# A change to a kernel

A Trainium2 kernel in raw Bass. Each change is traced through the code before it is run; then its result is given, and at the end why.

## The inputs

From the reference program:

~~~python
kernel_name = 'mk_early_fusion_embed_d1_tok_img1024_r4_f5883f'
~~~

The reference program's inputs, by name, type and shape:

~~~text
x: float32 [8, 64, 256, 4]
x_txt: int32 [8, 77]
itok_BS_0_4096: int32 [8, 77]
fside_BS_delta_x1: float32 [8, 77]
fside_BS_delta_x2: float32 [8, 77]
fside_BS_delta_y1: float32 [8, 77]
fside_BS_delta_y2: float32 [8, 77]
L0_tok_Wq_w: float32 [64, 64]
L0_tok_Wq_b: float32 [64]
L0_tok_Wk_w: float32 [64, 64]
L0_tok_Wk_b: float32 [64]
L0_tok_Wv_w: float32 [64, 64]
L0_tok_Wv_b: float32 [64]
L0_tok_w_bias: float32 [256, 256]
L0_tok_out_w: float32 [256, 256]
L0_tok_out_b: float32 [256]
L0_tok_ln_g: float32 [256]
L0_tok_ln_b: float32 [256]
L0_tok_local_mask: bool [256, 256]
L0_txt_loc_embeds: float32 [4097, 256]
L0_attn_ln1_g: float32 [2, 256]
L0_attn_ln1_b: float32 [2, 256]
L0_attn_wq: float32 [2, 256, 1024]
L0_attn_wk: float32 [2, 256, 1024]
L0_attn_wv: float32 [2, 256, 1024]
L0_attn_mem_k: float32 [2, 16, 32, 64]
L0_attn_mem_v: float32 [2, 16, 32, 64]
L0_attn_pre_proj: float32 [2, 16, 16]
L0_attn_post_proj: float32 [2, 16, 16]
L0_attn_wo: float32 [2, 1024, 256]
L0_attn_bo: float32 [2, 256]
L0_attn_ln2_g: float32 [2, 256]
L0_attn_ln2_b: float32 [2, 256]
L0_attn_w1: float32 [2, 256, 1024]
L0_attn_b1: float32 [2, 1024]
L0_attn_w2: float32 [2, 1024, 256]
L0_attn_b2: float32 [2, 256]
L0_ffn_gate_w: float32 [256, 32]
L0_ffn_shared_gate_w: float32 [256, 512]
L0_ffn_shared_up_w: float32 [256, 512]
L0_ffn_shared_down_w: float32 [512, 256]
L0_ffn_routed_gate_w: float32 [32, 256, 512]
L0_ffn_routed_up_w: float32 [32, 256, 512]
L0_ffn_routed_down_w: float32 [32, 512, 256]
~~~

## The kernel

This version passes the check below. Parts that the changes do not touch are left out, as marked.

~~~python
from contextlib import ExitStack
import numpy as np
import concourse.bass as bass
from concourse import mybir
F32 = mybir.dt.float32
I32 = mybir.dt.int32
U32 = mybir.dt.uint32
U8 = mybir.dt.uint8
ALU = mybir.AluOpType
ACT = mybir.ActivationFunctionType
AX = mybir.AxisListType
B, F, L, HD, D = 8, 64, 256, 4, 256
S_TXT = 77
SEQ = L + S_TXT
H, DH, MEM = 16, 64, 32
KEYS = SEQ + MEM
TILE0 = (0, 96, 224)
TILE_N = (96, 128, 109)
ROWS = 8
BLOCKS = -(-SEQ // ROWS)
GROUP0 = (0, 12, 28, BLOCKS)
FULL_ROWS = MEM // ROWS
EXPERTS, HID = 32, 512
SLOT_TILES = EXPERTS + (B * SEQ - EXPERTS) // 128
BIG = 3.4028234663852886e38
EPS = 1e-5
def all_rows(vector, rows):
    return bass.AP(vector.tensor, vector.offset, [[0, rows], [1, vector.shape[-1]]])
def block_width(n):
    return min(MEM + ROWS * (n + 1), KEYS)
def tile_of(n):
    return sum(n >= g for g in GROUP0[1:3])
def layer_norm_stats(dve, stats, moments, source):
    dve.bn_stats(stats, source)
    dve.drain()
    return dve.bn_aggr(moments, stats)
def tokens_stage(nc, a, c, state_h, state_x):
    with ExitStack() as ctx:
# ... lines 39 to 45 stand in the diff
        ew = sb("ew", [128, 2, L])
        mask8 = sb("mask8", [128, 2, L // 4], I32)
        maskf = sb("maskf", [128, 2, L])
        w_out = sb("w_out", [128, 2, D])
        gain = sb("gain", [128, D])
        shift = sb("shift", [128, D])
        ekv = sb("ekv", [128, 2, 2, D])
        e_q = sb("e_q", [128, 2, L])
        dq = sb("dq", [128, 2, L])
        rq = sb("rq", [128, 2, L])
        y_t = sb("y_t", [128, 2, L])
        stats = sb("stats", [128, 6])
        mom = sb("mom", [128, 2])
        rstd = sb("rstd", [128, 1])
        half = sb("half", [128, 1])
        xn = sb("xn", [128, D])
        xg = sb("xg", [128, D])
        ids = sb("ids", [S_TXT, B, 2], I32)
        idf = sb("idf", [S_TXT, B, 2])
        pad = sb("pad", [S_TXT, B, 2])
        idx = sb("idx", [S_TXT, B, 2], U32)
        fr = sb("fr", [S_TXT, 4, B])
        w4 = sb("w4", [S_TXT, 4, B])
        emb = sb("emb", [S_TXT, 2, D])
        mixed = sb("mixed", [S_TXT, D])
        p_kv = ps("p_kv", [128, 2, HD, 2, 64])
        p_q = ps("p_q", [128, 2, L])
        p_num = ps("p_num", [128, 2, L])
# ... lines 74 to 80 stand in the diff
        ek_done = sem("t_ek_done")
        eq_done = sem("t_eq_done")
        ekv_done = sem("t_ekv_done")
        nd_full = sem("t_nd_full")
        y_done = sem("t_y_done")
        h_full = sem("t_h_full")
        mom_done = sem("t_mom_done")
        rstd_done = sem("t_rstd_done")
        gathered = sem("t_gathered")
        text_done = sem("t_text_done")
        text_moved = sem("t_text_moved")
# ... lines 92 to 99 stand in the diff
                loads = [(w_q[:, :], a["Wq"]), (w_kv[:, :], a["Wkv"]), (id_b[:, :, :], a["id_b"]),
                         (ew[:, :, :], a["w_bias_t"].rearrange("(s p) t -> p s t", p=128)),
                         (mask8[:, :, :], a["mask_t"].rearrange("(s p) t -> p s t", p=128)),
                         (w_out[:, :, :], a["out_w"].rearrange("(c p) n -> p c n", p=128)),
# ... lines 104 to 118 stand in the diff
                pool.memset(half[:, :], -0.5)
                pool.drain()
                pool.wait_ge(idx_done, 1)
                for b in range(B):
                    if b:
                        pool.wait_ge(text_done, b)
                    for j in range(2):
                        pool.indirect_dma_start(emb[:, j, :], None, a["embeds"],
                                                bass.IndirectOffsetOnAxis(ap=idx[:, b, j:j + 1], axis=0)).then_inc(gathered, 16)
                    for k, n in enumerate((96, 96, 128, 128, 32)):
                        pool.wait_ge(mom_done, 5 * b + k + 1)
                        pool.tensor_scalar(rstd[0:n, :], mom[0:n, 1:2], EPS, None, ALU.add)
                        pool.drain()
                        pool.tensor_tensor(rstd[0:n, :], rstd[0:n, :], half[0:n, :], ALU.pow).then_inc(rstd_done, 1)
            @block.tensor
# ... lines 134 to 150 stand in the diff
                            for s in range(2):
# ... lines 152 to 174 stand in the diff
                dve.wait_ge(loaded, 16 * NLOAD)
                dve.tensor_copy(maskf[:, :, :], mask8[:, :, :].bitcast(U8))
                dve.tensor_copy(idf[:, :, :], ids[:, :, :]).then_inc(chain, 2)
                dve.drain()
                dve.tensor_tensor(ew[:, :, :], ew[:, :, :], maskf[:, :, :], ALU.mult).then_inc(chain, 1)
                dve.tensor_scalar(pad[:, :, :], idf[:, :, :], -1.0, 4097.0, ALU.is_equal, ALU.mult)
                dve.drain()
                dve.tensor_tensor(idx[:, :, :], idf[:, :, :], pad[:, :, :], ALU.add).then_inc(idx_done, 1)
# ... lines 183 to 188 stand in the diff
                    for s in range(2):
                        last = dve.tensor_tensor(ekv[:, s, 0, :].rearrange("p (h d) -> p h d", h=HD), p_kv[:, s, :, 1, :],
# ... lines 191 to 197 stand in the diff
                    dve.drain()
                    dve.tensor_tensor(y_t[:, :, :], p_num[:, :, :], rq[:, :, :], ALU.mult).then_inc(y_done, 1)
                    dve.wait_ge(gathered, 32 * b + 32)
                    dve.tensor_scalar(mixed[:, :], emb[:, 0, :], w4[:, 0, bass.ds(b, 1)], None, ALU.mult)
                    for k in range(1, 4):
                        dve.drain()
                        last = dve.scalar_tensor_tensor(mixed[:, :], emb[:, 1, :], w4[:, k, bass.ds(b, 1)], mixed[:, :], ALU.mult, ALU.add)
                    last.then_inc(text_done, 1)
                    k = 0
                    for g, n in enumerate((96, 128, 32)):
                        dve.drain()
                        dve.wait_ge(h_full, 3 * b + g + 1)
                        layer_norm_stats(dve, stats[0:n, :], mom[0:n, :], p_h[0:n, g, 0:D]).then_inc(mom_done, 1)
                        k += 1
                        dve.wait_ge(rstd_done, 5 * b + k)
                        dve.tensor_scalar(xn[0:n, :], p_h[0:n, g, 0:D], mom[0:n, 0:1], rstd[0:n, :], ALU.subtract, ALU.mult)
                        dve.drain()
                        dve.tensor_tensor(xg[0:n, :], xn[0:n, :], gain[0:n, :], ALU.mult)
                        dve.drain()
                        if g == 2:
                            dve.tensor_tensor(state_h[0:n, b, g, :], xg[0:n, :], shift[0:n, :], ALU.add)
                            dve.drain()
                            dve.wait_ge(text_moved, 16 * b + 16)
                            break
                        dve.tensor_tensor(state_h[0:n, b, g, :], xg[0:n, :], shift[0:n, :], ALU.add)
                        dve.drain()
                        layer_norm_stats(dve, stats[0:n, :], mom[0:n, :], state_h[0:n, b, g, :]).then_inc(mom_done, 1)
                        k += 1
                        dve.wait_ge(rstd_done, 5 * b + k)
                        dve.tensor_scalar(state_x[0:n, b, g, :], state_h[0:n, b, g, :], mom[0:n, 0:1], rstd[0:n, :],
                                          ALU.subtract, ALU.mult)
                        dve.drain()
                    n = TILE_N[2]
                    dve.tensor_scalar(xn[0:n, :], state_h[0:n, b, 2, :], 1.0, None, ALU.mult)
                    dve.drain()
                    layer_norm_stats(dve, stats[0:n, :], mom[0:n, :], xn[0:n, :])
                    dve.drain()
                    dve.tensor_copy(c["mom_last"][0:n, b, :], mom[0:n, :])
                    dve.drain().then_inc(b_done, 1)
        last_done = sem("t_last_done")
        with nc.Block() as block:
            rs = sb("rs_last", [128, B])
            mh = sb("mh_last", [128, B])
            n = TILE_N[2]
            @block.gpsimd
            def _(pool):
                pool.memset(mh[:, :], -0.5)
                pool.tensor_scalar(rs[0:n, :], c["mom_last"][0:n, :, 1], EPS, None, ALU.add)
                pool.drain()
                pool.tensor_tensor(rs[0:n, :], rs[0:n, :], mh[0:n, :], ALU.pow).then_inc(last_done, 1)
            @block.vector
            def _(dve):
                dve.wait_ge(last_done, 1)
                for b in range(B):
                    dve.tensor_scalar(state_x[0:n, b, 2, :], state_h[0:n, b, 2, :], c["mom_last"][0:n, b, 0:1], rs[0:n, b:b + 1],
                                      ALU.subtract, ALU.mult)
PAIRS = BLOCKS // 2
RING = 3
AHEAD = 3
PARTS = {"T": 2, "K": 8, "V": 2, "Q": 8, "PV": 8, "WO": 1, "T2": 2, "F1": 8, "F2": 1}
THIS, NEXT, LAST = range(3)
def body_plan():
    items = [[] for _ in range(PAIRS)]
    def pieces(kind, g, who=THIS):
        return [(kind, g, p, who) for p in range(PARTS[kind])]
    def stats(g, who, second):
# ... lines 264 to 271 stand in the diff
    items[7] += add(2, LAST, 1) + pieces("PV", 0)
    items[8] += pieces("K", 2)
    items[9] += add(0, THIS, 0) + stats(0, THIS, 1)
    items[10] += pieces("Q", 2) + pieces("T2", 0)
    items[11] += pieces("F1", 0)
    items[12] += add(0, THIS, 1)
# ... lines 278 to 288 stand in the diff
    opening = [x for x in sum(items, []) if x[3] == NEXT]
    ending = [x for x in sum(items, []) if x[3] == LAST]
    body = sum(items, [])
    def numbered(order, kinds):
        return {x: i for i, x in enumerate(x for x in order if x[0] in kinds)}
    place, place0, place9 = [numbered(x, PARTS) for x in (body, opening, ending)]
    ln_no, ln_no0, ln_no9 = [numbered(x, ("LN",)) for x in (body, opening, ending)]
    x_no, x_no9 = numbered(body, ("X",)), numbered(ending, ("X",))
    N_PIECES, N_LN, N_X = len(place), len(ln_no), len(x_no)
    PIECES0, LN0 = len(place0), len(ln_no0)
    assert N_PIECES % 2 == 0 and PIECES0 % 2 == 0 and PAIRS % RING == 0
    tails = [p for p in range(PAIRS) if block_width(2 * p) < 128 * (tile_of(2 * p) + 1)]
    with ExitStack() as ctx:
        sb = lambda n, s, d=F32: ctx.enter_context(nc.sbuf_tensor(n, s, d))
        ps = lambda n, s, d=F32: ctx.enter_context(nc.psum_tensor(n, s, d))
        sem = lambda n: ctx.enter_context(nc.semaphore(n))
        ident = c["ident"]
        wqkv = sb("wqkv", [128, 2, 3, 1024])
        wo = sb("wo", [128, 8, D])
        w1 = sb("w1", [128, 2, 1024])
        w2 = sb("w2", [128, 8, D])
        mem_v = sb("mem_v", [MEM, 1024])
        mem_k = sb("mem_k", [128, 2, 8, MEM])
        rows1 = sb("rows1", [1, 2, D])
        ones1 = sb("ones1", [1, 128])
        gb1 = sb("gb1", [128, 2, 2])
        gb2 = sb("gb2", [128, 2, 2])
        b1 = sb("b1", [128, 8])
        mixb = sb("mixb", [128, 2, 2, H])
        eye8 = sb("eye8", [128, ROWS])
        diag = sb("diag", [128, ROWS])
        mixes = sb("mixes", [128, 2, 2, H, ROWS])
        pre_mix = sb("pre_mix", [128, 128])
        post_mix = sb("post_mix", [128, 128])
        k_t = sb("k_t", [128, 8, KEYS])
        v = sb("v", [128, 3, 1024])
        q_bd = sb("q_bd", [128, 16, 8, 32])
        xn = sb("xn_a", [128, D])
        xn_t = sb("xn_t", [128, 2, MEM + 336])
        xn2_t = sb("xn2_t", [128, 2, 128])
        dots = sb("dots", [128, 2, KEYS])
        mixed = sb("mixed_a", [128, 2 * RING, KEYS])
        work = sb("work", [128, 2, KEYS])
        vals = sb("vals", [128, 2 * RING, 8, 8])
        nmax = sb("nmax", [128, 2 * RING])
        rsum = sb("rsum", [128, 2 * RING])
        rinv = sb("rinv", [128, 2 * RING])
        kept = sb("kept", [128, 2, KEYS])
        prob = sb("prob", [128, 2 * RING, 384])
        post = sb("post", [128, 2 * RING, 128])
        attn_t = sb("attn_t", [128, 4, H, 128])
        wide_t = sb("wide_t", [128, 8, 128])
        delta = sb("delta", [128, D])
        junk = sb("junk_a", [128, D])
        s1 = sb("s1", [128, 1])
        s2 = sb("s2", [128, 1])
        nmean = sb("nmean", [128, 1])
        var = sb("var", [128, 1])
        rstd = sb("rstd_a", [128, 1])
        nmr = sb("nmr", [128, 1])
        half, eps, minus, per, nper, carry_p, carry_a, carry_b, carry_v = [sb(k, [128, 1]) for k in (
            "half_a", "eps_a", "minus_a", "per_a", "nper_a", "carry_p", "carry_a", "carry_b", "carry_v")]
        zeros = sb("zeros_a", [128, 384])
        p_dots = ps("p_dots", [128, 2, 512])
        p_mix = ps("p_mix", [128, 2, 512])
        p_post = ps("p_post", [128, 2, 512])
        p_any = ps("p_any", [128, 2, 512])
        w_a, w_b, s_c, s_set, s_mixes = sem("a_weights_a"), sem("a_weights_b"), sem("a_consts"), sem("a_set"), sem("a_mixes")
        dots_full, dots_out, mix_full, mix_out, max_ready, nmax_ready, exp_ready, prob_ready, post_scaled, post_full, attn_out = [
            sem("a_" + k) for k in ("dots_full", "dots_out", "mix_full", "mix_out", "max_ready", "nmax_ready", "exp_ready",
                                    "prob_ready", "post_scaled", "post_full", "attn_out")]
        mask_ready, threshold_ready, selected, premix_ready = [
            sem("a_" + k) for k in ("mask_ready", "threshold_ready", "selected", "premix_ready")]
        piece_full, piece_out, x_added = sem("a_piece_full"), sem("a_piece_out"), sem("a_x_added")
        s1_ready, mean_ready, s2_ready, rstd_ready, xn_ready = [sem("a_" + k) for k in ("s1", "mean", "s2", "rstd", "xn")]
        NA, NB = 5, 6
        def counts(it):
            return (it * PAIRS + AHEAD, it * N_PIECES + PIECES0, it * N_LN + LN0, it * N_X + 1)
        def out_count(mode, it, x):
            if mode == "opening":
                return place0[x] + 1
            return counts(it)[1] + (place if mode == "body" else place9)[x] + 1
        def pipeline(mode, engine, start, middle, item):
# ... lines 372 to 379 left out
            else:
                for s in range(PAIRS):
                    if s:
                        start(s)
                    for x in items[s]:
# ... lines 385 to 389 left out
        def run(engine, program):
            program("opening", 0)
            with engine.Fori(0, 2 * B) as it:
# ... lines 393 to 401 left out
        with nc.Block() as block:
            @block.sync
            def _(sp):
                for dst, src in ((eye8[:, :], a["eye8"]), (diag[:, :], a["diag"]), (ones1[:, :], a["ones"][:, 0:128]),
                                 (mem_k[:, :, :, :], a["mem_k"])):
                    sp.dma_start(dst, src).then_inc(s_c, 16)
                for l in range(2):
                    for j, name in enumerate(("pre", "post")):
                        m = a[name][l]
                        src = bass.AP(m.tensor, m.offset, [[H, H], [0, ROWS], [1, H]])
                        sp.dma_start(mixb[:, l, j, :], src).then_inc(s_c, 16)
                def load_a(l):
                    for dst, src in ((wqkv[:, :, 1, :], a["wk"][l].rearrange("(c p) n -> p c n", p=128)),
# ... lines 415 to 417 left out
                        sp.dma_start(dst, src).then_inc(w_a, 16)
                def load_b(l):
                    for dst, src in ((wo[:, :, :], a["wo"][l].rearrange("(c p) n -> p c n", p=128)),
# ... lines 421 to 423 left out
                        sp.dma_start(dst, src).then_inc(w_b, 16)
                load_a(0)
                load_b(0)
                sp.wait_ge(piece_out, counts(B - 1)[1] + place[("V", 1, 1, THIS)] + 1)
                load_a(1)
                sp.wait_ge(piece_out, counts(B)[1] + place[("F2", 2, 0, LAST)] + 1)
                load_b(1)
            @block.gpsimd
            def _(pool):
# ... lines 433 to 437 left out
                for q in (nmax_ready, mask_ready, prob_ready):
                    pool.sem_inc(q, AHEAD)
                pool.sem_inc(x_added, 1)
                pool.drain().then_inc(s_set, 1)
                def program(mode, it):
# ... lines 443 to 447 left out
                    def select(p):
# ... lines 449 to 456 left out
                        for n in (2 * p, 2 * p + 1):
                            r6, w = n % (2 * RING), block_width(n)
                            pool.tensor_tensor(kept[:, n % 2, 0:w], kept[:, n % 2, 0:w], mixed[:, r6, 0:w], ALU.add)
# ... lines 460 to 465 left out
                    def start(s):
# ... lines 467 to 480 left out
                        if p >= 0:
                            pool.wait_ge(mix_out, pairs + p + 1)
                            for n in (2 * p, 2 * p + 1):
                                d0, w = MEM + ROWS * (n % BLOCKS), block_width(n % BLOCKS)
                                m = mixed[:, n % (2 * RING), d0:w]
                                pool.tensor_tensor(m, m, diag[:, 0:w - d0], ALU.add)
# ... lines 487 to 489 left out
                    def item(x):
                        kind, g, p, who = x
                        n = TILE_N[g]
                        if kind == "X":
# ... lines 494 to 496 left out
                            pool.tensor_tensor(h, h, delta[0:n, :], ALU.add)
                            pool.drain().then_inc(x_added, 1)
                        elif kind == "LN":
# ... lines 500 to 505 left out
                            pool.tensor_tensor(rstd[0:n, :], var[0:n, :], eps[0:n, :], ALU.add)
# ... lines 507 to 515 left out
            def _(pe):
                pe.sem_inc(dots_full, AHEAD)
                pe.sem_inc(mix_full, AHEAD)
                pe.sem_inc(post_full, AHEAD)
                pe.wait_ge(s_c, 16 * 8)
                pe.wait_ge(s_set, 1)
                def program(mode, it):
# ... lines 523 to 531 left out
                    def start(s):
# ... lines 533 to 544 left out
                        if mode == "opening" and p == 0:
                            out(("Q", 0, 7, NEXT))
                        if mode == "body" and p == PAIRS:
                            out(("Q", 0, 7, NEXT))
                        if mode == "body" and 2 * p in GROUP0[1:3]:
                            out(("Q", tile_of(2 * p), 7, THIS))
# ... lines 551 to 566 left out
                    def item(x):
# ... lines 568 to 571 left out
                        n, t0 = TILE_N[g], TILE0[g]
# ... lines 573 to 575 left out
                        if kind in ("T", "T2"):
                            if p == 0:
                                if who == NEXT and mode == "body":
                                    pe.wait_ge(w_a, layer_next * (16 * NA) + 16 * NA)
                                pe.wait_ge(xn_ready, lns + lno[("LN", g, 0 if kind == "T" else 1, who)] + 1)
                            last = pe.transpose(bank[:, 0:n], xn[0:n, 128 * p:128 * p + 128], ident[0:n, 0:n])
                        elif kind == "K":
                            if p == 0 and ("T", g, 1, who) in where:
                                out(("T", g, 1, who))
                            for j in range(2):
                                last = pe.matmul(bank[:, 0:n], wqkv[:, j, 1, 128 * p:128 * p + 128], xn_t[:, j, MEM + t0:MEM + t0 + n],
                                                 start=(j == 0), stop=(j == 1))
                        elif kind == "V":
# ... lines 589 to 592 left out
                            if g == 0:
                                last = pe.matmul(bank[0:m, :], ident[0:MEM, 0:128], mem_v[:, 512 * p:512 * p + 512], start=False, stop=True)
                        elif kind == "Q":
                            m = 8 * (-(-n // 8))
                            for j in range(2):
                                last = pe.matmul(bank[:, 0:m], wqkv[:, j, 0, 128 * p:128 * p + 128], xn_t[:, j, MEM + t0:MEM + t0 + m],
                                                 start=(j == 0), stop=(j == 1))
                        elif kind == "PV":
                            if p == 0 and who == LAST:
# ... lines 602 to 611 left out
                        elif kind in ("WO", "F2"):
                            if kind == "WO":
                                src, w, r = wide_t, wo, 0
                                out(("PV", g, 7, who))
                                if mode == "body" and who == THIS and g == 0:
                                    pe.wait_ge(w_b, (it // B) * (16 * NB) + 16 * NB)
                                if who == LAST:
                                    pe.wait_ge(w_b, 16 * NB)
                            else:
                                src, w, r = wide_t, w2, 1
                                out(("F1", g, 7, who))
# ... lines 623 to 625 left out
                        elif kind == "F1":
                            if p == 0:
                                out(("T2", g, 1, who))
# ... lines 629 to 634 left out
            def _(act):
                for q in (dots_out, mix_out, exp_ready, post_scaled, attn_out):
                    act.sem_inc(q, AHEAD)
                act.wait_ge(s_set, 1)
                act.wait_ge(s_mixes, 1)
                def program(mode, it):
# ... lines 641 to 691 left out
                    def item(x):
                        kind, g, p, who = x
                        n, t0 = TILE_N[g], TILE0[g]
                        rows = state_x[0:n, slot[who], g, :]
                        if kind == "MK":
# ... lines 697 to 701 left out
                        if kind == "PM":
# ... lines 703 to 728 left out
                        if kind == "T":
                            last = act.activation(xn_t[:, p, MEM + t0:MEM + t0 + n], bank[:, 0:n], ACT.Identity,
                                                  scale=gb1[:, p, 0:1], bias=gb1[:, p, 1:2])
                        elif kind == "T2":
                            last = act.activation(xn2_t[:, p, 0:n], bank[:, 0:n], ACT.Identity, scale=gb2[:, p, 0:1], bias=gb2[:, p, 1:2])
                        elif kind == "K":
                            last = act.activation(k_t[:, p, MEM + t0:MEM + t0 + n], bank[:, 0:n], ACT.Copy)
# ... lines 736 to 738 left out
                        elif kind == "Q":
# ... lines 740 to 744 left out
                        elif kind == "PV":
                            last = act.activation(wide_t[:, p, 0:n], bank[:, 0:n], ACT.Copy)
                        elif kind == "F1":
# ... lines 748 to 755 left out
            def _(dve):
                for q in (max_ready, threshold_ready):
                    dve.sem_inc(q, AHEAD)
# ... lines 759 to 789 left out
def router_stage(nc, a, c, state_h, state_x, m):
    with ExitStack() as ctx:
        sb = lambda n, s, d=F32: ctx.enter_context(nc.sbuf_tensor(n, s, d))
        ps = lambda n, s, d=F32: ctx.enter_context(nc.psum_tensor(n, s, d))
        sem = lambda n: ctx.enter_context(nc.semaphore(n))
        ident = c["ident"]
# ... lines 796 to 817 left out
        stats = sb("stats_m", [128, 6])
# ... lines 819 to 831 left out
        before = sb("before", [128, EXPERTS])
# ... lines 833 to 854 left out
        def over_tiles(engine, first, tile, following):
# ... lines 856 to 860 left out
            with engine.Fori(0, B - 1) as b:
                entry(b, False)
            entry(B - 1, True)
        with nc.Block() as block:
            @block.sync
            def _(sp):
                for dst, src in ((gate[:, :, :], a["gate_w"].rearrange("(c p) n -> p c n", p=128)),
# ... lines 868 to 871 left out
                                 (ones_r[:, :], a["ones"][:, 0:128]), (ones_c[:, :], a["ones_c"])):
                    sp.dma_start(dst, src).then_inc(loaded, 16)
                sp.wait_ge(ready, 1)
                for k in range(ZC):
                    n = SLOT_TILES // ZC
                    sp.dma_start(m["xs"][128 * n * k:128 * n * (k + 1), :].rearrange("(t p) n -> p t n", p=128),
                                 zero[:, :].unsqueeze(1).broadcast_to([128, n, D])).then_inc(zeroed, 16)
                sp.wait_ge(zeroed, 16 * ZC)
            @block.gpsimd
            def _(pool):
# ... lines 882 to 889 left out
                with pool.Fori(0, B) as b:
                    t0 = pool.snap(b * 3)
                    for g in range(3):
                        n = TILE_N[g]
                        pool.wait_ge(mom_ready, t0 + g + 1)
                        pool.tensor_tensor(rstd[0:n, :], mom[0:n, 1:2], eps[0:n, :], ALU.add)
# ... lines 896 to 906 left out
            def _(pe):
                pe.wait_ge(loaded, 16 * NL)
                pe.wait_ge(ready, 1)
                def transpose(b, g):
                    n, t = TILE_N[g], b * 3 + g
                    pe.wait_ge(xn_ready, t + 1)
                    for j in range(2):
                        last = pe.transpose(p_t[:, j, 0:n], xn[0:n, 128 * j:128 * j + 128], ident[0:n, 0:n])
# ... lines 915 to 941 left out
                pe.matmul(p_l2[0:1, 0:SLOT_TILES], e_col[0:SLOT_TILES, :],
                          ident[0:SLOT_TILES, 0:SLOT_TILES], start=True, stop=True).then_inc(row_full, 1)
# ... lines 944 to 958 left out
            def _(dve):
                dve.wait_ge(loaded, 16 * NL)
                dve.wait_ge(ready, 1)
                def normalise(b, g):
                    n, t = TILE_N[g], b * 3 + g
                    h, x = state_h[0:n, b, g, :], state_x[0:n, b, g, :]
                    dve.tensor_tensor(h, h, x, ALU.add)
                    dve.drain()
                    layer_norm_stats(dve, stats[0:n, :], mom[0:n, :], h).then_inc(mom_ready, 1)
                    dve.wait_ge(rstd_ready, t + 1)
                    dve.tensor_scalar(xn[0:n, :], h, mom[0:n, 0:1], rstd[0:n, :], ALU.subtract, ALU.mult).then_inc(xn_ready, 1)
                def tile(b, g, ahead):
# ... lines 971 to 985 left out
                    dve.tensor_scalar(d_s[0:n, :], e_s[0:n, :], 1.0, None, ALU.add)
# ... lines 987 to 995 left out
                    dve.tensor_tensor(run[:, :], run[:, :], p_c[0:1, :], ALU.add)
                    dve.drain()
                    dve.tensor_reduce(rank[0:n, bass.ds(t, 1)], junk[0:n, :], AX.X, ALU.add)
                    dve.wait_ge(y_full, t + 1)
                    dve.tensor_tensor(h, h, p_y[0:n, :], ALU.add)
                    dve.drain()
                over_tiles(dve, normalise, tile, normalise)
                dve.tensor_scalar(tiles_i[:, :], run[:, :], 127.0, None, ALU.add)
# ... lines 1004 to 1008 left out
                dve.tensor_tensor_scan(bounds[:, 0, :], ones_e[:, :], tiles_f[:, :], 0.0, ALU.mult, ALU.add)
# ... lines 1010 to 1017 left out
                dve.tensor_reduce(slot_f[:, :], spread[:, :, :], AX.X, ALU.add)
                dve.tensor_reduce(e_col[:, :], before[:, :], AX.X, ALU.add)
                dve.drain()
                dve.tensor_scalar(e_col[:, :], e_col[:, :], EXPERTS - 1.0, None, ALU.min).then_inc(col_ready, 1)
                dve.tensor_tensor(m["slot"][:, :], slot_f[:, :], rank[:, :], ALU.add).then_inc(slots_ready, 1)
                dve.wait_ge(row_full, 1)
                dve.tensor_copy(m["experts"][:, :], p_l2[0:1, 0:SLOT_TILES])
def experts_stage(nc, a, c, m):
# ... lines 1026 to 1028 left out
    with ExitStack() as ctx:
        sb = lambda n, s, d=F32: ctx.enter_context(nc.sbuf_tensor(n, s, d))
        ps = lambda n, s, d=F32: ctx.enter_context(nc.psum_tensor(n, s, d))
        sem = lambda n: ctx.enter_context(nc.semaphore(n))
        ident = c["ident"]
# ... lines 1034 to 1053 left out
        with nc.Block() as block:
            @block.sync
            def _(sp):
                def load(i, k):
                    t, u = number(i, k), k % RING
                    e = sp.value_load(m["experts"][0:1, bass.ds(t, 1)], min_val=0, max_val=EXPERTS - 1)
                    sp.dma_start(xs[:, u, :], m["xs"].rearrange("(t p) n -> t p n", p=128)[t]).then_inc(in_x[u], 16)
                    sp.dma_start(wg[:, u, :, :], a["rg"][e].rearrange("(c p) n -> p c n", p=128)).then_inc(in_w[u], 16)
                    sp.dma_start(wu[:, u, :, :], a["ru"][e].rearrange("(c p) n -> p c n", p=128)).then_inc(in_w[u], 16)
                    sp.dma_start(wd[:, u, :, :], a["rd"][e].rearrange("(c p) n -> p c n", p=128)).then_inc(in_w[u], 16)
                def store(i, k):
                    sp.wait_ge(y_out, number(i, k) + 3)
                    sp.dma_start(m["ys"].rearrange("(t p) n -> t p n", p=128)[number(i, k)], y[:, k % 2, :]).then_inc(stored[k % 2], 16)
                for k in range(RING):
                    load(0, k)
                with sp.Fori(0, LOOPS) as i:
                    for k in range(RING):
                        sp.wait_ge(y_full, number(i, k) + 1)
# ... lines 1072 to 1075 left out
                for u in range(2):
                    sp.wait_ge(stored[u], 16 * (SLOT_TILES // 2) + 16)
            @block.tensor
            def _(pe):
                def transpose(i, k):
                    u = k % RING
                    pe.wait_ge(in_x[u], round_of(i, k) * 16 + 16)
                    for j in range(2):
                        last = pe.transpose(p_t[:, 0, j, :], xs[:, u, 128 * j:128 * j + 128], ident[:, :])
# ... lines 1085 to 1109 left out
                with pe.Fori(0, LOOPS) as i:
# ... lines 1111 to 1118 left out
            def _(act):
# ... lines 1120 to 1126 left out
                with act.Fori(0, LOOPS) as i:
# ... lines 1128 to 1135 left out
            def _(dve):
                dve.sem_inc(y_out, 2)
                for u in range(2):
                    dve.sem_inc(stored[u], 16)
# ... lines 1140 to 1147 left out
                with dve.Fori(0, LOOPS) as i:
# ... lines 1149 to 1155 left out
def combine_stage(nc, out, state_h, m):
    RING = 6
    with ExitStack() as ctx:
        sem = lambda n: ctx.enter_context(nc.semaphore(n))
# ... lines 1160 to 1162 left out
        with nc.Block() as block:
# ... lines 1164 to 1172 left out
            def _(dve):
                for t, (b, g) in enumerate(tiles):
                    n = TILE_N[g]
                    dve.wait_ge(fetched[t % RING], 16 * (t // RING + 1))
                    dve.tensor_tensor(state_h[0:n, b, g, :], state_h[0:n, b, g, :], got[0:n, t % RING, :], ALU.add).then_inc(added, 1)
            @block.sync
            def _(sp):
                for t, (b, g) in enumerate(tiles):
                    sp.wait_ge(added, t + 1)
                    sp.dma_start(out[b, TILE0[g]:TILE0[g] + TILE_N[g], :], state_h[0:TILE_N[g], b, g, :]).then_inc(stored, 16)
                sp.wait_ge(stored, 16 * len(tiles))
def move_rows(nc, state_h, h_rows, back):
    with nc.semaphore("moved_in" if back else "moved_out") as moved, nc.Block() as block:
        @block.sync
        def _(sp):
            for g, n in enumerate(TILE_N):
                pair = (state_h[0:n, :, g, :], h_rows[g, 0:n])
                sp.dma_start(*(pair if back else pair[::-1])).then_inc(moved, 16)
            sp.wait_ge(moved, 48)
def build(nc, a, out):
    with ExitStack() as ctx:
        sb = lambda n, s, d=F32: ctx.enter_context(nc.sbuf_tensor(n, s, d))
        state_x = sb("state_x", [128, B + 1, 3, D])
        c = {"ident": sb("ident", [128, 128]), "mom_last": sb("mom_last", [128, B, 2])}
# ... lines 1197 to 1209 left out
def kernel(**x):
    import concourse.bacc as _bacc
    from concourse.bass_utils import run_bass_kernel_spmd as _run
    t = {k: np.asarray(v) for k, v in x.items()}
# ... lines 1214 to 1220 left out
    arrays = {
        "x": t["x"], "ids": np.stack([t["x_txt"], t["itok_BS_0_4096"]], 0).transpose(2, 1, 0),
        "fractions": np.stack([t["fside_BS_delta_" + k] for k in ("x1", "x2", "y1", "y2")], 0).transpose(2, 0, 1),
        "Wq": cat([tok("Wq_w").T, row(tok("Wq_b"))]),
        "Wkv": cat([cat([tok("Wk_w").T, row(tok("Wk_b"))]), cat([tok("Wv_w").T, row(tok("Wv_b"))])], 1),
        "id_b": cat([np.broadcast_to(eye[:64, None, :64], (64, HD, 64)), tok("out_b").reshape(1, HD, 64)]),
        "w_bias_t": tok("w_bias").T, "mask_t": np.ascontiguousarray(tok("local_mask").T).view(np.int32),
# ... lines 1228 to 1236 left out
        "ident": eye, "ones": np.ones((1, L * HD), np.float32), "ones_c": np.ones((128, 1), np.float32),
        "eye8": eye[:ROWS, :ROWS][i8],
        "diag": np.where(np.arange(ROWS)[None, :] <= i8[:, None], np.float32(0), np.float32(-BIG / 2)),
        "tri": np.triu(np.ones((128, 128), np.float32), 1),
# ... lines 1241 to 1244 left out
    arrays = {k: np.ascontiguousarray(v) for k, v in arrays.items()}
    a = {k: nc.dram_tensor("in_" + k, v.shape, mybir.dt.from_np(v.dtype), kind="ExternalInput").ap() for k, v in arrays.items()}
    out = nc.dram_tensor("out_0", (B, SEQ, D), F32, kind="ExternalOutput").ap()
    build(nc, a, out)
    r = _run(nc, [{"in_" + k: v for k, v in arrays.items()}], core_ids=[0])
    return r.results[0]["out_0"]
~~~

## The check

Each version is built for the chip and then run in the instruction-level simulator with its race detector on. The run must end, and the outputs must be finite and agree with the reference within bounds. A version can fail by a data race, a semaphore race, a deadlock, NaN or inf, wrong values, a read of memory that it has not written, or a refusal by the build. The simulator fills memory that was never written with NaN and refuses most reads of bytes that still belong to an earlier tile. The race detector takes semaphore waits and drains, with what follows from them, as order. Queue order serves between TensorE's matmuls and transposes, except in the row-tile case below; on another engine it does not order a compute instruction's write after an earlier compute instruction's read, whatever the distance. It also counts as data races, when nothing orders them, two engines on one PSUM bank and 32-partition quadrant, reads included; two matmuls from different row tiles of one tiling mode into one bank and quadrant; and two Pool instructions in which different Q7 cores both read or both write the same 16 partitions, the cores being counted from each operand's start partition. A wait on an engine's compute instruction covers its earlier compute instructions. Most reads of SBUF or PSUM bytes last written under another tensor's name are refused, padding included.

## Change 1, to the kernel above

~~~diff
--- before.py
+++ after.py
@@ -39,7 +39,7 @@
         sb = lambda n, s, d=F32: ctx.enter_context(nc.sbuf_tensor(n, s, d))
         ps = lambda n, s, d=F32: ctx.enter_context(nc.psum_tensor(n, s, d))
         sem = lambda n: ctx.enter_context(nc.semaphore(n))
-        xa = sb("xa", [65, L * HD])
+        xa = sb("xa", [65, 2, L * HD])
         w_q = sb("w_q", [65, 64])
         w_kv = sb("w_kv", [65, 128])
         id_b = sb("id_b", [65, HD, 64])
@@ -74,7 +74,7 @@
         p_den = ps("p_den", [128, 2, L])
         p_h = ps("p_h", [128, 3, 512])
         loaded = sem("t_loaded")
-        x_in = sem("t_x_in")
+        x_in = [sem("t_x_in0"), sem("t_x_in1")]
         ready = sem("t_ready")
         kv_full = sem("t_kv_full")
         q_full = sem("t_q_full")
@@ -92,8 +92,8 @@
         b_done = sem("t_b_done")
         idx_done = sem("t_idx_done")
         chain = sem("t_chain")
-        NLOAD = 12
-        xv = xa[:, :].rearrange("c (l h) -> c h l", h=HD)
+        NLOAD = 13
+        xv = [xa[:, u, :].rearrange("c (l h) -> c h l", h=HD) for u in range(2)]
         with nc.Block() as block:
             @block.sync
             def _(sp):
@@ -104,15 +104,25 @@
                          (gain[:, :], all_rows(a["ln_g"], 128)),
                          (shift[:, :], all_rows(a["ln_b"], 128)),
                          (ids[:, :, :], a["ids"]), (fr[:, :, :], a["fractions"]),
-                         (c["ident"][:, :], a["ident"]), (xa[64:65, :], a["ones"])]
+                         (c["ident"][:, :], a["ident"]), (xa[64:65, 0, :], a["ones"]), (xa[64:65, 1, :], a["ones"])]
                 assert len(loads) == NLOAD
                 for dst, src in loads:
                     sp.dma_start(dst, src).then_inc(loaded, 16)
-                with sp.Fori(0, B) as b:
-                    sp.wait_ge(b_done, b + 1)
-                    sp.dma_start(xa[0:64, :], a["x"][b].rearrange("c l h -> c (l h)")).then_inc(x_in, 16)
+                def load_x(b, u):
+                    sp.dma_start(xa[0:64, u, :], a["x"][b].rearrange("c l h -> c (l h)")).then_inc(x_in[u], 16)
+                def move_text(b):
                     sp.wait_ge(text_done, b + 1)
                     sp.dma_start(state_h[32:32 + S_TXT, b, 2, :], mixed[:, :]).then_inc(text_moved, 16)
+                for u in range(2):
+                    load_x(u, u)
+                with sp.Fori(0, B // 2 - 1) as i:
+                    for u in range(2):
+                        b = i * 2 + u
+                        move_text(b)
+                        sp.wait_ge(h_full, 3 * b + 3)
+                        load_x(i * 2 + (u + 2), u)
+                for b in (B - 2, B - 1):
+                    move_text(b)
                 sp.wait_ge(text_moved, 16 * B)
             @block.gpsimd
             def _(pool):
@@ -134,17 +144,21 @@
             def _(pe):
                 pe.wait_ge(loaded, 16 * NLOAD)
                 pe.wait_ge(ready, 1)
-                with pe.Fori(0, B) as b:
-                    pe.wait_ge(x_in, 16 * b + 16)
+                def project(i, u):
+                    x = xv[u % 2]
+                    pe.wait_ge(x_in[u % 2], 16 * (i + u // 2) + 16)
                     for s in range(2):
                         for h in range(HD):
-                            last = pe.matmul(p_kv[:, s, h, :, :], xv[:, h, s * 128:s * 128 + 128], w_kv[:, :], start=(h == 0), stop=True,
+                            last = pe.matmul(p_kv[:, s, h, :, :], x[:, h, s * 128:s * 128 + 128], w_kv[:, :], start=(h == 0), stop=True,
                                              skip_group_check=True)
                     last.then_inc(kv_full, 1)
+                    pe.wait_ge(eq_done, i * 2 + u + 1)
                     for h in range(HD):
-                        last = pe.matmul(p_q[64 * (h % 2):64 * (h % 2) + 64, h // 2, :], w_q[:, :], xv[:, h, :],
+                        last = pe.matmul(p_q[64 * (h % 2):64 * (h % 2) + 64, h // 2, :], w_q[:, :], x[:, h, :],
                                          start=(h // 2 == 0), stop=True, skip_group_check=True)
                     last.then_inc(q_full, 1)
+                def mix(i, u):
+                    b, x = i * 2 + u, xv[u]
                     pe.wait_ge(ekv_done, b + 1)
                     for out, j in ((p_num, 0), (p_den, 1)):
                         for m in range(2):
@@ -152,23 +166,34 @@
                                 last = pe.matmul(out[:, m, :], ekv[:, s, j, m * 128:m * 128 + 128], ew[:, s, :],
                                                  start=(m == 0 and s == 0), stop=(s == 1), skip_group_check=True)
                     last.then_inc(nd_full, 1)
-                    pe.wait_ge(y_done, b + 1)
+                    pe.wait_ge(y_done, b + 2)
+                    pe.wait_ge(b_done, b + 1)
                     for g, (t0, n) in enumerate(((0, 96), (96, 128), (224, 32))):
                         for m in range(2):
                             pe.matmul(p_h[0:n, g, 0:D], y_t[:, m, t0:t0 + n], w_out[:, m, :], start=(m == 0), stop=False,
                                       skip_group_check=True)
                         for h in range(HD):
-                            last = pe.matmul(p_h[0:n, g, 64 * h:64 * h + 64], xv[:, h, t0:t0 + n], id_b[:, h, :],
+                            last = pe.matmul(p_h[0:n, g, 64 * h:64 * h + 64], x[:, h, t0:t0 + n], id_b[:, h, :],
                                              start=False, stop=True, skip_group_check=True)
                         last.then_inc(h_full, 1)
+                project(0, 0)
+                with pe.Fori(0, B // 2 - 1) as i:
+                    for u in range(2):
+                        mix(i, u)
+                        project(i, u + 1)
+                mix(B // 2 - 1, 0)
+                project(B // 2 - 1, 1)
+                mix(B // 2 - 1, 1)
             @block.scalar
             def _(act):
                 act.wait_ge(chain, 3)
                 act.activation(ew[:, :, :], ew[:, :, :], ACT.Exp).then_inc(ready, 1)
+                act.sem_inc(eq_done, 1)
                 with act.Fori(0, B) as b:
                     act.wait_ge(kv_full, b + 1)
                     act.activation(ekv[:, :, 1, :].rearrange("p s (h d) -> p s h d", h=HD), p_kv[:, :, :, 0, :], ACT.Exp).then_inc(ek_done, 1)
                     act.wait_ge(q_full, b + 1)
+                    act.wait_ge(y_done, b + 1)
                     act.activation(e_q[:, :, :], p_q[:, :, :], ACT.Exp, scale=-1.0).then_inc(eq_done, 1)
             @block.vector
             def _(dve):
@@ -183,6 +208,7 @@
                 for k, (u, v) in enumerate(((1, 3), (1, 2), (0, 3), (0, 2))):
                     dve.tensor_tensor(w4[:, k, :], fr[:, u, :], fr[:, v, :], ALU.mult)
                 dve.wait_ge(ready, 1)
+                dve.sem_inc(y_done, 1)
                 dve.drain().then_inc(b_done, 1)
                 with dve.Fori(0, B) as b:
                     dve.wait_ge(ek_done, b + 1)
@@ -191,7 +217,7 @@
                                                  ekv[:, s, 1, :].rearrange("p (h d) -> p h d", h=HD), ALU.mult)
                     last.then_inc(ekv_done, 1)
                     dve.wait_ge(nd_full, b + 1)
-                    dve.wait_ge(eq_done, b + 1)
+                    dve.wait_ge(eq_done, b + 2)
                     dve.scalar_tensor_tensor(dq[:, :, :], e_q[:, :, :], 1.0, p_den[:, :, :], ALU.add, ALU.mult)
                     dve.drain()
                     dve.reciprocal(rq[:, :, :], dq[:, :, :])
@@ -264,8 +290,11 @@
         return [("LN", g, second, who), ("N", g, second, who)]
     def add(g, who, second):
         return pieces("F2" if second else "WO", g, who) + [("X", g, second, who)]
-    items[2] += pieces("Q", 1) + pieces("PV", 2, LAST)[:2]
-    items[3] += pieces("PV", 2, LAST)[2:]
+    items[1] += pieces("K", 1)
+    items[1] += pieces("K", 1)
+    items[1] += pieces("K", 1)
+    items[2] += pieces("Q", 1)
+    items[3] += pieces("PV", 2, LAST)
     items[4] += add(2, LAST, 0) + stats(2, LAST, 1)
     items[5] += pieces("V", 0) + pieces("T2", 2, LAST)
     items[6] += pieces("F1", 2, LAST)
@@ -278,11 +307,11 @@
     items[13] += pieces("V", 2) + stats(0, NEXT, 0)
     items[14] += pieces("V", 1) + pieces("T", 0, NEXT)
     items[15] += pieces("PV", 1)
-    items[16] += add(1, THIS, 0)
-    items[17] += [("MK", 0, 0, NEXT)] + pieces("K", 0, NEXT) + pieces("Q", 0, NEXT) + stats(1, THIS, 1)
-    items[18] += [("PM", 0, 0, NEXT)] + pieces("T2", 1) + pieces("F1", 1) + stats(1, NEXT, 0)
-    items[19] += pieces("T", 1, NEXT) + add(1, THIS, 1) + stats(2, NEXT, 0)
-    items[20] += pieces("T", 2, NEXT) + pieces("K", 1, NEXT)
+    items[16] += add(1, THIS, 0) + stats(1, THIS, 1)
+    items[17] += [("MK", 0, 0, NEXT)] + pieces("K", 0, NEXT) + pieces("Q", 0, NEXT)
+    items[18] += [("PM", 0, 0, NEXT)] + pieces("T2", 1) + stats(1, NEXT, 0)
+    items[19] += pieces("T", 1, NEXT) + pieces("F1", 1) + stats(2, NEXT, 0)
+    items[20] += pieces("T", 2, NEXT) + add(1, THIS, 1)
     return items
 def attention_stage(nc, a, c, state_x):
     items = body_plan()
~~~

### Trace

1. Hunks, in order.
 - `xa` becomes `[65, 2, L * HD]` (4 KiB more per partition) and `x_in` becomes two semaphores.
 - `NLOAD` goes to 13, and `xv` is a list of two views.
 - SP: a second ones row; `load_x` and `move_text`; two x slots.
 - PE: the batch loop is split into `project` and `mix`, with new waits on `eq_done` and `b_done`; the `y_done` wait is now b + 2.
 - ACT: an initial `sem_inc(eq_done, 1)` and a wait on `y_done`.
 - DVE: an initial `sem_inc(y_done, 1)`; the `eq_done` wait is now b + 2.
 - `body_plan`: `items[1] += pieces("K", 1)` appears three times with who THIS, and `pieces("K", 1, NEXT)` leaves item 20. `PV` 2 LAST moves whole to item 3. Items 16 to 20 shift `stats`, `F1` and `add` of tile 1.

2. x loads. The list has one more entry than before, matching `NLOAD = 13`. Slot 0 takes b = 0, 2, 4, 6 and slot 1 takes b = 1, 3, 5, 7. `project(i, u)` waits `16 * (i + u // 2) + 16` on `x_in[u % 2]`. For (0,0) that is slot 0 at 16; for (0,1), slot 1 at 16; for the call u + 1 = 2 at i = 0, slot 0 at 32; for (3,1), slot 1 at 64. Each slot receives four loads, 64 in total. Does a reload overwrite x still being read? `load_x(b + 2)` follows `sp.wait_ge(h_full, 3 * b + 3)`, and the residual matmuls of `mix(b)` are the last readers of that slot. A slot's next load is issued only after the previous one was consumed, so no two share a count. Closed.

3. `p_q` and `e_q`. `project` for b waits `eq_done` at b + 1; with the initial 1, that is the `e_q` activation of b - 1, the reader of `p_q`. ACT writes `e_q` for b after `y_done` at b + 1, which is y of b - 1; on DVE that instruction follows the read of `e_q` into `dq` and a drain. DVE reads `e_q` for b after `eq_done` at b + 2, the activation for b. Is there a cycle? `project(b)` needs ACT b - 1; ACT b needs y(b - 1) and `q_full`; y(b) needs ACT b and `nd_full` from `mix(b)`, whose first part needs only `ekv_done`. The order advances. Closed.

4. `p_kv`, `ekv`, `p_num`, `p_den`, `p_h`. `project(b + 1)` follows `mix(b)`, which waited `ekv_done` at b + 1; that covers DVE's read of `p_kv`, and ACT's through `ek_done`. ACT rewrites `ekv` only after `kv_full` of b + 1, which covers the matmuls of `mix(b)`. `mix(b + 1)` rewrites `p_num` after `ekv_done` b + 2, issued by DVE after y(b). `p_h` is rewritten after `b_done` at b + 1, where the initial drain gives 1 and each DVE trip adds one, so trip b - 1 has finished. `y_t` for b + 1 follows DVE's waits on `h_full` of b. Closed.

5. Text. `mixed` for b + 1 is written after `text_moved` at 16 * b + 16, waited in the `g == 2` branch. `move_text` runs six times in the loop and twice after it, eight in all, which fits `16 * B`. Closed.

6. Is SBUF growth an issue? The tokens stage gains 4 KiB, and its tensors are released before attention's much larger set. Skipped.

7. The tripled `K` 1 line. Each tuple is `("K", 1, p, THIS)`, since `who=THIS` is the default, so the three lists hold equal tuples. `numbered` is `{x: i for i, x in enumerate(x for x in order if x[0] in kinds)}`. A repeated key keeps its last index while enumerate counts every occurrence. Unless a left-out line puts pieces in an earlier item, the 24 entries of `items[1]` occupy positions 0 to 23, and `place[("K", 1, p, THIS)]` is 16 + p.

8. Do the asserts catch this? Unique pieces over the three tiles: T 6, K 24, V 6, Q 24, PV 24, WO 3, T2 6, F1 24, F2 3, in total 120. `N_PIECES = len(place)` is 120, even. The opening holds T 2 + K 8 + Q 8 + T 2 + T 2, which is 22, even. Neither assertion fires. Yet a body trip runs 136 pieces, because `for x in items[s]:` walks the list with repeats, and places reach 135.

9. What does the first copy wait for? After the opening, 22 pieces are full and out. In trip 0 the first copy of `("K", 1, 0, THIS)` is the 23rd piece, but its number is 22 + 16 = 38. The lines that take the number and wait (568 to 571, 573 to 575, and ACT's start of a piece) are left out. The numbers that are printed for pieces are `out_count`, giving `counts(it)[1] + place[x] + 1`, here 39. In a hardware loop, ACT needs some count to know that a piece is full, and `place` is the only numbering of pieces. If PE waits for a bank's earlier piece to be out, that is about 37, while `piece_out` stands at 22 and nothing further on PE's queue can run. If instead only ACT waits by this number, it asks `piece_full` for 39 while PE, if a wait of its own for the two banks in `p_any` limits it, cannot supply 17 more pieces before ACT empties one. Both lead to a permanent wait in trip 0.

10. Could the hidden lines count occurrences instead? Then trip 0 could proceed, since later places include the repeats. Trip 1's base is `1 * 120 + 22` = 142, but 158 pieces were already issued, so every `out` wait in trip 1 passes 16 pieces early, and the drift grows by 16 a trip. `out(("Q", 0, 7, NEXT))` and the `wide_t` waits would then not order their readers, which is a race. No reading of the printed lines lets this pass.

11. Other plan changes. `K` 1 THIS runs at item 1, well before block 12 (pair 6) needs tile 1 of `k_t`, and before `load_a(1)`, which follows `V` 1 at item 14. Its `xn_t` was written by `T` 1 NEXT in the previous trip or the opening. One copy would therefore have been placed soundly. `F1` 1 at item 19 precedes `F2` at item 20, and `PV` 2 LAST at item 3 follows the trip boundary, so `wide_t` is used in sequence. `stats(1, THIS, 1)` at 16 has its `T2` at 18 before `stats(1, NEXT, 0)` uses `xn` again. Closed.

12. Weighing: the token stage's double buffering holds. The certain fault is the threefold piece with one number: it asks for counts 16 ahead of the pieces issued, so PE and ACT stop in the first body trip. A race is second, only if the unseen waits count differently. Forecast: deadlock.

Verdict before the run: it deadlocks (chance of passing: 3 in 100).

### Result

The version deadlocked.

~~~text
DeadlockException: Deadlock detected!
simulate(): machine quiescent with 19 timeline(s) still parked — deadlock:
  Core 0: ACT waits for PE, PE waits for ACT.
  The program has branches, so an instruction said to be still to come may never run.
  Core 0: ACT is stuck at I-3411 (Activation, kernel.py:764): a_piece_full (Sem142) is 22 and must be >= 39. PE I-1763 (Matmult, kernel.py:615) would add 1, but comes 1 instruction after I-1762, where PE is stuck; 155 more instructions would add to it.
  Core 0: 
~~~

## Trying a fix

Steps 7 and 9 found it: ACT needs a_piece_full at 39, 22 + 16 + 1, while the count stands at 22 and PE is stuck at I-1762. The cut message hides PE's wait. Keeping one of the three `pieces("K", 1)` lines gives every piece one number.

~~~diff
--- before.py
+++ after.py
@@ -291,6 +291,4 @@
     def add(g, who, second):
         return pieces("F2" if second else "WO", g, who) + [("X", g, second, who)]
-    items[1] += pieces("K", 1)
-    items[1] += pieces("K", 1)
     items[1] += pieces("K", 1)
     items[2] += pieces("Q", 1)
~~~

With one copy, `place` runs 0 to 119 and the first K piece asks for 23, the next piece issued. The opening stays at 22 pieces, and tile 1 of `k_t` is ready before pair 6 through the `out` wait on Q. The new schedule of items 3 and 16 to 20 has not yet run, so a left-out wait on `attn_t` or `xn` could still race. That risk seems small, and a pass is likely. Chance of passing: 88 in 100.

The patched version passed the check.

The run confirms that with one copy the whole program passes, the moved items 3 and 16 to 20 included; the patched version was not run on a chip. The forecast's remark on left-out waits for `attn_t` or `xn` was a guess. The patch cures the fault and gives up no overlap or other part of the change.

## Why change 1 failed

The rule comes from the code: `numbered` gives one number to each distinct tuple, so the plan may hold each numbered tuple only once. Before the change the pieces of `K` 1 stood once, in item 20 with NEXT; both assertions test evenness and a multiple of `RING`, not repeats. The semaphore waits are in the program itself, so a chip would hang as well (not run); the Trainium skill's page on debugging hangs names unsatisfiable semaphore waits as a cause.

The trace in hindsight. The forecast was right, by the real cause. Steps 7 and 9 decided it, and the recounts of step 8 hold: 120 unique pieces, 136 issued, places to 135.

Step 9 rested partly on left-out wait lines; the result settles that ACT uses the dict's number, so step 10's alternative of counting occurrences falls away. PE's own wait remains unprinted, but the message has PE stuck one instruction before the increment that would make `a_piece_full` 23, so step 9's second case, in which only ACT waits, falls away too. Steps 2 to 5 on the token stage and step 11 on the other plan moves agree with the pass of the patched version, which keeps all of those lines. Step 6 skipped the sum; the program was built and run.

To carry over. When an edit to a schedule list can repeat an item, check whether its numbering is a dict keyed by that item: a repeat keeps the last index, and a semaphore count derived from it at an earlier copy can exceed what has been issued by then.
